# A change to a kernel

A Trainium2 kernel in raw Bass. Each change is traced through the code before it is run; then its result is given, and at the end why.

## The inputs

From the reference program:

~~~python
kernel_name = 'mk_gnn_preln_d1_gnn_r8_af5081'
_drawn_inputs = setup_inputs
def setup_inputs(seed: int=0):
    np.random.seed(seed)
    _w = jnp.asarray
    def _rec_inputs():
        import jax
        import jax.numpy as jnp
        _gk = jax.random.key(seed)
        x = -0.000202 + 1 * jax.random.normal(jax.random.fold_in(_gk, 1), (12500, 128), jnp.float32)
        src = jax.random.randint(jax.random.fold_in(_gk, 2), (200000,), 0, 12500, jnp.int32)
        dst = jax.random.randint(jax.random.fold_in(_gk, 3), (200000,), 0, 12500, jnp.int32)
        _o = jnp.argsort(dst, stable=True)
        src = src[_o]
        dst = dst[_o]
        return (x, src, dst)
    x, src, dst = _rec_inputs()
    def _L0_gnn_setup():
        import jax, jax.numpy as jnp
        import numpy as np
        N, E, F, H, L = (6250, 75000, 128, 128, 5)
        key = jax.random.key(seed)
        ks = jax.random.split(key, 16)
        s = 1.0 / np.sqrt(H)
        u = lambda k, shape: jax.random.uniform(k, shape, jnp.float32, -s, s)
        return {'x': jax.random.normal(ks[0], (N, F), jnp.float32), 'edge_index': jax.random.randint(ks[1], (2, E), 0, N, jnp.int64), 'enc_w1': u(ks[2], (H, F)), 'enc_b1': u(ks[3], (H,)), 'enc_w2': u(ks[4], (H, H)), 'enc_b2': u(ks[5], (H,)), 'conv_w': u(ks[6], (L, H, H)), 'gru_wih': u(ks[7], (3 * H, H)), 'gru_whh': u(ks[8], (3 * H, H)), 'gru_bih': u(ks[9], (3 * H,)), 'gru_bhh': u(ks[10], (3 * H,)), 'dec_w1': u(ks[11], (H, H)), 'dec_b1': u(ks[12], (H,)), 'dec_w2': u(ks[13], (F, H)), 'dec_b2': u(ks[14], (F,))}
    _L0_gnn_all = _L0_gnn_setup()
    _L0_gnn_in = {k: v for k, v in _L0_gnn_all.items() if k in ('enc_w1', 'enc_b1', 'enc_w2', 'enc_b2', 'conv_w', 'gru_wih', 'gru_whh', 'gru_bih', 'gru_bhh', 'dec_w1', 'dec_b1', 'dec_w2', 'dec_b2')}
    del _L0_gnn_all
    return {'x': x, 'src': src, 'dst': dst, 'L0_gnn_enc_w1': _L0_gnn_in['enc_w1'], 'L0_gnn_enc_b1': _L0_gnn_in['enc_b1'], 'L0_gnn_enc_w2': _L0_gnn_in['enc_w2'], 'L0_gnn_enc_b2': _L0_gnn_in['enc_b2'], 'L0_gnn_conv_w': _L0_gnn_in['conv_w'], 'L0_gnn_gru_wih': _L0_gnn_in['gru_wih'], 'L0_gnn_gru_whh': _L0_gnn_in['gru_whh'], 'L0_gnn_gru_bih': _L0_gnn_in['gru_bih'], 'L0_gnn_gru_bhh': _L0_gnn_in['gru_bhh'], 'L0_gnn_dec_w1': _L0_gnn_in['dec_w1'], 'L0_gnn_dec_b1': _L0_gnn_in['dec_b1'], 'L0_gnn_dec_w2': _L0_gnn_in['dec_w2'], 'L0_gnn_dec_b2': _L0_gnn_in['dec_b2']}
def setup_inputs(seed=0):
    import zlib
    import numpy as np
    out = dict(_drawn_inputs(seed))
    spreads = {}
    factors = {'L0_gnn_enc_w1': 3.444,
     'L0_gnn_enc_b1': 5.835,
     'L0_gnn_enc_w2': 3.867,
     'L0_gnn_enc_b2': 9.198,
     'L0_gnn_conv_w': 4.2,
     'L0_gnn_gru_wih': 2.715,
     'L0_gnn_gru_whh': 21.298,
     'L0_gnn_gru_bih': 200.0,
     'L0_gnn_gru_bhh': 200.0,
     'L0_gnn_dec_b1': 8.0,
     'L0_gnn_dec_b2': 4.985}
    for name, (base, spread) in spreads.items():
        noise = np.random.default_rng([zlib.crc32(name.encode()), seed]).standard_normal(out[name].shape)
        drawn = base * np.exp(spread * noise) if base else spread * noise
        out[name] = jnp.asarray(drawn.astype(out[name].dtype))
    for name, factor in factors.items():
        out[name] = (out[name] * factor).astype(out[name].dtype)
    return out
~~~

## The kernel

This version passes the check below. Parts that the changes do not touch are left out, as marked.

~~~python
from contextlib import ExitStack
import concourse.bass as bass
from concourse import mybir
P = 128
F32 = mybir.dt.float32
BF16 = mybir.dt.bfloat16
FP16 = mybir.dt.float16
FP8 = mybir.dt.float8e4
I32 = mybir.dt.int32
ALU = mybir.AluOpType
ACT = mybir.ActivationFunctionType
AX_X = mybir.AxisListType.X
N_NODES = 12500
N_EDGES = 200000
LAYERS = 5
H = 128
EPS = 1e-5
CHUNK = 512
J = CHUNK // P
CHUNKS = -(-N_NODES // CHUNK)
LAST = CHUNKS - 1
LAST_J = -(-(N_NODES - LAST * CHUNK) // P)
NODES_PAD = LAST * CHUNK + LAST_J * P
BLOCKS = NODES_PAD // P
TILES = -(-N_EDGES // P)
GT = 8
GROUPS = -(-TILES // GT)
GROUP_NODES = NODES_PAD // GROUPS
TILE_NODES = GROUP_NODES // GT
MARGIN = 64
TILE_WINDOW = TILE_NODES + 2 * MARGIN
WINDOW = GROUP_NODES + 2 * MARGIN
OLD = WINDOW - GROUP_NODES
STEPS = CHUNK // GROUP_NODES
ITER_TILES = STEPS * GT
TAIL_GROUPS = GROUPS - LAST * STEPS
SLOTS = 4
TILE_COLS = CHUNKS * ITER_TILES
AGG_COLS = (GROUPS - 1) * GROUP_NODES + WINDOW
QUARTER = 96
HALF = 2 * QUARTER
STRIP = 2 * HALF
STRIPS = LAST // 2
DENSE = STRIPS * STRIP
DENSE_CHUNKS = DENSE // CHUNK
BURST = DENSE_CHUNKS + STRIPS
SUB = 16
SUBS = HALF // SUB
Q_SUBS = QUARTER // SUB
SUB_TILES = 4
ALL_SUBS = LAST * SUBS
KEYS = BLOCKS * SUB
PIECES = 4
PARTS = STEPS
SPLITS = 3
COUNT_SCALE = 0.25
SQUARES_LIMIT = (16 * COUNT_SCALE) ** 2
PICK = SUB_TILES * 3
FIRST_COLS = -(-TILE_COLS // P)
def cuts(n, parts):
    return [(n * i + parts - 1) // parts for i in range(parts + 1)]
PIECE_AT = cuts(BLOCKS, PIECES)
PART_AT = cuts(BLOCKS, PARTS)
PART_BLOCKS = max(b - a for a, b in zip(PART_AT, PART_AT[1:]))
PIECE_BLOCKS = max(b - a for a, b in zip(PIECE_AT, PIECE_AT[1:]))
assert GROUP_NODES * GROUPS == NODES_PAD and GROUPS % SLOTS == 0 and STEPS == 2 * SLOTS and TAIL_GROUPS == SLOTS
assert MARGIN + NODES_PAD <= AGG_COLS and MARGIN <= GROUP_NODES and TILE_NODES * GT == GROUP_NODES
assert DENSE_CHUNKS * CHUNK == DENSE and KEYS < 2048 and PIECE_BLOCKS * SUB <= CHUNK and SUBS % 2 == 0
assert STEPS * (LAST - BURST) == LAST and SUB_TILES * P * COUNT_SCALE < 240
W_ENC1, W_ENC2, W_IH, W_HH, W_DEC1, W_DEC2, W_CONV = 0, 1, 2, 5, 8, 9, 10
W_BLOCKS = W_CONV + LAYERS
B_ENC1, B_ENC2, B_IH, B_HH, B_DEC1 = 0, 1, 2, 5, 8
B_COLS = 9
R, Z, N = 0, 1, 2
DUMP_ROWS = P
G_STEPS = 10
N_LOADS = 7
PREP_LIMITS, PREP_OUTSIDE, PREP_STATS, PREP_BUILD = 9, 14, 25, 38
KEY_STEPS = 5
def tiles_of(c, s):
    return min(GT, TILES - (c * STEPS + s) * GT) if isinstance(c, int) else GT
def wait(engine, semaphore, value):
    if not isinstance(value, int) or value > 0:
        engine.wait_ge(semaphore, value)
class Counts:
    def __init__(self, layer, dense):
        self.layer, self.dense = layer, dense
        self.v = layer * CHUNKS
        skip = DENSE_CHUNKS * STEPS - 1
        self.group = layer * GROUPS - (skip * layer if dense else 0)
        first = DENSE_CHUNKS - 1
# ... lines 92 to 97 left out
        before = total * self.layer - (skipped * self.layer if self.dense else 0)
# ... lines 99 to 101 left out
def gnn(nc, x, src, dst, dst_next, firsts, weights, biases, dec_b2, out):
    table = [nc.dram_tensor(f"table{i}", (NODES_PAD, H), F32, kind="Internal").ap() for i in range(2)]
    states = nc.dram_tensor("states", (CHUNKS, P, CHUNK), F32, kind="Internal").ap()
    adjacency = nc.dram_tensor("adjacency", (4 * STRIPS, P, BLOCKS * QUARTER // 2), BF16, kind="Internal").ap()
    sums = nc.dram_tensor("sums", (NODES_PAD + DUMP_ROWS, H), F32, kind="Internal").ap()
    def chunk_rows(rows, c, j):
        if j == J:
            return rows[0:LAST * CHUNK, :].rearrange("(c j p) f -> c p j f", p=P, j=J)[c, :, :, :]
        return rows[LAST * CHUNK:NODES_PAD, :].rearrange("(j p) f -> p j f", p=P)
    def by_tile(tile, j):
        return tile[:, 0:j * H].rearrange("p (j f) -> p j f", f=H)
    ctx = ExitStack()
    with ctx:
        def sb(name, shape, dt=F32):
            return ctx.enter_context(nc.sbuf_tensor(name, shape, dt))
        def ps(name):
            return ctx.enter_context(nc.psum_tensor(name, [P, CHUNK], F32))
        def sem(name):
            return ctx.enter_context(nc.semaphore(name))
        agg = sb("agg", [P, AGG_COLS])
# ... lines 122 to 142 left out
        h_old = [sb("h_old0", [P, CHUNK]), sb("h_old1", [P, CHUNK])]
        gate_r = sb("gate_r", [P, CHUNK])
        gate_z = sb("gate_z", [P, CHUNK])
        pre_n = sb("pre_n", [P, CHUNK])
        gate_n = sb("gate_n", [P, CHUNK])
        diff = sb("diff", [P, CHUNK])
        h_new = sb("h_new", [P, CHUNK])
        table_stage = sb("table_stage", [P, CHUNK])
        x_stage = sb("x_stage", [P, CHUNK])
        relu_h, decT, out_stage = gate_r, diff, table_stage
        m_in = [table_stage, x_stage]
        mean = sb("mean", [P, BLOCKS])
        rstd = sb("rstd", [P, BLOCKS])
# ... lines 156 to 215 left out
        r_ps, z_ps, hn_ps, in_ps = ps("r_ps"), ps("z_ps"), ps("hn_ps"), ps("in_ps")
# ... lines 217 to 245 left out
        agg_added = sem("agg_added")
        h_loaded = [sem("h_loaded0"), sem("h_loaded1")]
# ... lines 248 to 250 left out
        gru = sem("gru")
# ... lines 252 to 270 left out
        strip_out = sem("strip_out")
# ... lines 272 to 291 left out
        def wblock(k):
            return w[:, k * H:(k + 1) * H]
# ... lines 294 to 303 left out
                with engine.Else():
                    for layer in range(1, LAYERS):
                        dense(Counts(layer, True))
        def old_state(k, c, paired):
            if not paired:
                return 0, 16 * (k.v + c + 1)
            evens, odds = (CHUNKS + 1) // 2, CHUNKS // 2
            return (c % 2, 16 * ((CHUNKS + (k.layer - 1) * evens if c % 2 == 0 else (k.layer - 1) * odds) + c // 2 + 1))
        @block.sync
        def _(sp):
            sp.dma_start(x_rows[:, 0:NODES_PAD].rearrange("p (k f) -> p k f", f=H),
                         x.rearrange("(k p) f -> p k f", p=P)).then_inc(x_loaded, 16)
            def store_state(u, c, j, ready, count):
                sp.wait_ge(ready, count)
                sp.dma_start(states[c, :, 0:j * P], h_new[:, 0:j * P]).then_inc(state_stored, 16)
            def store_table(t, u, c, j):
                sp.wait_ge(table_out, u + 1)
                sp.dma_start(chunk_rows(table[t], c, j), by_tile(table_stage, j)).then_inc(table_stored, 16)
            def store_out(c, j):
                wait(sp, out_ready, c)
                sp.dma_start(by_tile(x_stage, j), chunk_rows(x, c, j)).then_inc(x_again, 16)
                sp.wait_ge(out_ready, c + 1)
                sp.dma_start(chunk_rows(out, c, j), by_tile(out_stage, j)).then_inc(out_stored, 16)
            def encoded(c, j):
                store_state(c, c, j, h0_ready, c + 1)
                store_table(0, c, c, j)
# ... lines 330 to 332 left out
            def load_old(v, c, j, buffer, used):
                wait(sp, gru, 5 * (v - used) + 3)
                sp.dma_start(h_old[buffer][:, 0:j * P], states[c, :, 0:j * P]).then_inc(h_loaded[buffer], 16)
            def finish(layer, v, c, j):
                if layer < LAYERS - 1:
                    store_state(v + CHUNKS, c, j, gru, 5 * v + 5)
                    store_table((layer + 1) % 2, v + CHUNKS, c, j)
                else:
                    store_out(c, j)
            def pick(c, u):
                for q in range(u * Q_SUBS, (u + 1) * Q_SUBS):
                    first = sp.value_load(start_i[0:1, bass.ds(c * SUBS + q, 1)], min_val=0, max_val=TILE_COLS - SUB_TILES)
                    sp.dma_start(picked[:, q * PICK:(q + 1) * PICK],
                                 edge_info[:, bass.ds(first * 3, PICK)]).then_inc(picked_loaded[u], 16)
            def store_quarter(c, u):
                sp.wait_ge(adj_out, (c * 2 + (u + 1)) * (Q_SUBS * PIECES))
# ... lines 349 to 382 left out
            def dense(k):
                def load_part(i, p):
                    wait(sp, part_used, (k.layer - 1) * STRIPS * PARTS + i * PARTS + (p - 1))
                    a, e = PART_AT[p], PART_AT[p + 1]
                    rows = adjacency.rearrange("(i h) p e -> i p h e", h=4)[i, :, :, a * QUARTER // 2:e * QUARTER // 2]
                    sp.dma_start(strip_part[:, p % 2, :, 0:(e - a) * QUARTER].bitcast(BF16), rows).then_inc(part_loaded[p % 2], 16)
# ... lines 389 to 396 left out
                    sp.wait_ge(adj_stored[u], 16 * LAST)
                load_part(0, 0)
                load_part(0, 1)
                rows = list(range(CHUNKS))
                each = -(-CHUNKS // (PARTS - 1))
                for p in range(2, PARTS + 1):
                    for c in rows[(p - 2) * each:(p - 1) * each]:
                        load_rows(c, J if c < LAST else LAST_J)
                    if p < PARTS:
                        load_part(0, p)
                with sp.Fori(1, STRIPS) as i:
                    for p in range(PARTS):
                        load_part(i, p)
                v = k.v
                load_old(v, 0, J, 0, 1)
                load_old(v + 1, 1, J, 1, 2)
                with sp.Fori(0, (LAST - 2) // 2) as i:
                    for odd in range(2):
                        c = i * 2 + odd
                        finish(k.layer, c + v, c, J)
                        load_old(c + (v + 2), c + 2, J, odd, 2)
                finish(k.layer, v + LAST - 2, LAST - 2, J)
                load_old(v + LAST, LAST, LAST_J, 0, 2)
                finish(k.layer, v + LAST - 1, LAST - 1, J)
                finish(k.layer, v + LAST, LAST, LAST_J)
            def general():
                def one_chunk(layer, c, j):
                    v = c + layer * CHUNKS
                    wait(sp, gru, 5 * (v - 1) + 3)
                    sp.sem_inc(turns[3], 1)
                    wait(sp, g_turned, v)
                    sp.dma_start(h_old[0][:, 0:j * P], states[c, :, 0:j * P]).then_inc(h_loaded[0], 16)
                    sp.dma_start(by_tile(sum_rows, j), chunk_rows(sums[0:NODES_PAD, :], c, j)).then_inc(g_rows, 16)
                    finish(layer, v, c, j)
                for layer in range(LAYERS):
                    sp.wait_ge(state_stored, 16 * CHUNKS * (layer + 1))
                    sp.wait_ge(g_zeros, layer + 1)
                    sp.dma_start(sums.rearrange("(p r) f -> p (r f)", p=P), agg[:, 0:NODES_PAD + DUMP_ROWS]).then_inc(g_cleared, 16)
                    sp.wait_ge(g_scattered, 16 * TILES * (layer + 1))
                    one_chunk(layer, 0, J)
                    with sp.Fori(1, LAST) as c:
                        one_chunk(layer, c, J)
                    one_chunk(layer, LAST, LAST_J)
# ... lines 440 to 494 left out
            def dense(k):
                pool.wait_ge(table_stored, 16 * CHUNKS * (k.layer + 1))
                gather_half(k, DENSE_CHUNKS - 1, 1, [STEPS - 1])
                with pool.Fori(DENSE_CHUNKS, LAST) as c:
                    both_halves(k, c)
                tail(k)
            def general():
                def one_tile(layer, t):
                    wait(pool, g_scattered, 16 * (layer * TILES + t))
                    pool.sem_inc(turns[0], 1)
                    nc.gpsimd.tensor_copy(tile_src[:, :], src_all[:, bass.ds(t, 1)]).then_inc(g_src, 1)
                    pool.wait_ge(g_src, layer * TILES + t + 1)
                    pool.sem_inc(turns[0], 1)
                    nc.gpsimd.indirect_dma_start(tile_messages, None, table[layer % 2],
                                                 bass.IndirectOffsetOnAxis(ap=tile_src[:, 0:1], axis=0)).then_inc(g_gathered, 16)
                    pool.wait_ge(g_step, G_STEPS * (layer * TILES + t + 1))
                    pool.sem_inc(turns[0], 1)
                    nc.gpsimd.indirect_dma_start(sums, bass.IndirectOffsetOnAxis(ap=tile_index[:, 0:1], axis=0),
                                                 tile_sums, None, compute_op=ALU.add).then_inc(g_scattered, 16)
                for layer in range(LAYERS):
                    pool.wait_ge(table_stored, 16 * CHUNKS * (layer + 1))
                    pool.wait_ge(g_cleared, 16 * (layer + 1))
                    one_tile(layer, 0)
                    with pool.Fori(1, TILES) as t:
                        one_tile(layer, t)
# ... lines 520 to 527 left out
        def _(act):
# ... lines 529 to 551 left out
            def gates(v, j):
                n = j * P
                act.wait_ge(gates_ps, 4 * v + 1)
                wait(act, gru, 5 * v)
                nc.scalar.activation(gate_r[:, 0:n], r_ps[:, 0:n], ACT.Sigmoid, bias=b_rz[:, R:R + 1]).then_inc(gates_rz, 1)
                act.wait_ge(gates_ps, 4 * v + 2)
                nc.scalar.activation(gate_z[:, 0:n], z_ps[:, 0:n], ACT.Sigmoid, bias=b_rz[:, Z:Z + 1]).then_inc(gates_rz, 1)
            def candidate(v, j):
                n = j * P
                act.wait_ge(gru, 5 * v + 2)
                nc.scalar.activation(gate_n[:, 0:n], pre_n[:, 0:n], ACT.Tanh, bias=b[:, B_IH + N:B_IH + N + 1]).then_inc(cand, 1)
            def make_table(v, c, j):
                n = j * P
                act.wait_ge(table_sum, v + (CHUNKS + 1))
                act.wait_ge(table_stored, 16 * (v + CHUNKS))
                nc.scalar.activation(table_stage[:, 0:n], table_ps[:, 0:n], ACT.Copy).then_inc(table_out, 1)
            def decode(v, c, j):
                n = j * P
                act.wait_ge(gru, 5 * v + 5)
                wait(act, dec1_done, c)
                nc.scalar.activation(relu_h[:, 0:n], h_new[:, 0:n], ACT.Relu).then_inc(relu_ready, 1)
                act.wait_ge(dec1_done, c + 1)
                wait(act, dec2_done, c)
                nc.scalar.activation(decT[:, 0:n], table_ps[:, 0:n], ACT.Relu, bias=b[:, B_DEC1:B_DEC1 + 1]).then_inc(decT_ready, 1)
                act.wait_ge(dec_biased, c + 1)
                nc.scalar.activation(out_stage[:, 0:n], out_stage[:, 0:n], ACT.Sigmoid).then_inc(dec_sig, 1)
            def chunk(layer, v, c, j):
                gates(v, j)
                candidate(v, j)
                (make_table if layer < LAYERS - 1 else decode)(v, c, j)
            def all_chunks(layer):
                v = layer * CHUNKS
                with act.Fori(0, LAST) as c:
                    chunk(layer, c + v, c, J)
                chunk(layer, v + LAST, LAST, LAST_J)
# ... lines 587 to 622 left out
            def dense(k):
                def split(n, c, odd, j):
                    rows = bass.ds(c * J, j)
                    act.wait_ge(m_loaded[odd], loads_of(k, c, odd))
                    wait(act, part_used, (k.layer - 1) * STRIPS * PARTS)
                    nc.scalar.activation(parts[:, rows, 0, :], by_tile(m_in[odd], j), ACT.Copy).then_inc(split_act, 1)
                    act.wait_ge(split_dve, 2 * n + 1)
                    nc.scalar.activation(parts[:, rows, 1, :], by_tile(diff, j), ACT.Copy).then_inc(split_act, 1)
                n = (k.layer - 1) * CHUNKS
                with act.Fori(0, LAST // 2) as i:
                    split(i * 2 + n, i * 2, 0, J)
                    split(i * 2 + (n + 1), i * 2 + 1, 1, J)
                split(n + LAST, LAST, 0, LAST_J)
                with act.Fori(0, STRIPS) as i:
                    act.wait_ge(part_used, (i + ((k.layer - 1) * STRIPS + 1)) * PARTS)
                    nc.scalar.activation(agg[:, bass.ds(i * STRIP + MARGIN, STRIP)], strip_ps[:, 0:STRIP], ACT.Copy,
                                         scale=1 / COUNT_SCALE).then_inc(strip_out, 1)
                all_chunks(k.layer)
            def general():
                for layer in range(LAYERS):
                    all_chunks(layer)
            choose(act, general, gathering, dense)
        @block.vector
        def _(dve):
# ... lines 647 to 749 left out
            def select_next(k, c, s, end):
                if s + 1 < STEPS:
                    if not (isinstance(c, int) and c == LAST and s + 1 >= end):
                        select(k, c, s + 1)
                else:
                    stage(k, c + 1)
                    select(k, c + 1, 0)
            def add(k, c, s, first=False):
                at = c * CHUNK + s * GROUP_NODES
                g = c * STEPS + (k.group + s)
                part = agg_ps[s % 2]
                dve.wait_ge(summed, g + 1)
                wait(dve, agg_added, 2 * g)
                cols = agg[:, bass.ds(at, OLD)]
                if first:
                    ops.tensor_copy(cols, part[:, 0:OLD]).then_inc(agg_added, 1)
                else:
                    ops.tensor_tensor(cols, cols, part[:, 0:OLD], ALU.add).then_inc(agg_added, 1)
                ops.tensor_copy(agg[:, bass.ds(at + OLD, GROUP_NODES)], part[:, OLD:WINDOW]).then_inc(agg_added, 1)
            def gru_step(layer, v, j, h, i_n):
                n = j * P
                dve.wait_ge(gates_rz, 2 * v + 1)
                dve.wait_ge(gates_ps, 4 * v + 3)
                wait(dve, cand, v)
                ops.scalar_tensor_tensor(out=pre_n[:, 0:n], in0=hn_ps[:, 0:n], scalar=b[:, B_HH + N:B_HH + N + 1],
                                         in1=gate_r[:, 0:n], op0=ALU.add, op1=ALU.mult).then_inc(gru, 1)
                dve.wait_ge(gru, 5 * v + 1)
                dve.wait_ge(gates_ps, 4 * v + 4)
                ops.tensor_tensor(pre_n[:, 0:n], pre_n[:, 0:n], i_n[:, 0:n], ALU.add).then_inc(gru, 1)
                dve.wait_ge(cand, v + 1)
                if layer == LAYERS - 1:
                    wait(dve, dec2_done, v - layer * CHUNKS)
                ops.tensor_tensor(diff[:, 0:n], h[:, 0:n], gate_n[:, 0:n], ALU.subtract).then_inc(gru, 1)
                dve.wait_ge(gru, 5 * v + 3)
                dve.wait_ge(gates_rz, 2 * v + 2)
                ops.tensor_tensor(diff[:, 0:n], diff[:, 0:n], gate_z[:, 0:n], ALU.mult).then_inc(gru, 1)
                dve.wait_ge(gru, 5 * v + 4)
                if layer < LAYERS - 1:
                    dve.wait_ge(table_sum, v + CHUNKS)
                    dve.wait_ge(state_stored, 16 * (v + CHUNKS))
                else:
                    dve.wait_ge(state_stored, 16 * CHUNKS * LAYERS)
                    dve.wait_ge(table_sum, CHUNKS * LAYERS)
                    wait(dve, relu_ready, v - layer * CHUNKS)
                ops.tensor_tensor(h_new[:, 0:n], diff[:, 0:n], gate_n[:, 0:n], ALU.add).then_inc(gru, 1)
            def decode(c, j):
                n = j * P
                dve.wait_ge(dec2_done, c + 1)
                wait(dve, out_stored, 16 * c)
                b2 = b2_all[:, :].rearrange("p (a f) -> p a f", a=1).broadcast_to([P, j, H])
                ops.tensor_tensor(by_tile(out_stage, j), by_tile(dec_ps, j), b2, ALU.add).then_inc(dec_biased, 1)
                dve.wait_ge(dec_sig, c + 1)
                dve.wait_ge(x_again, 16 * (c + 1))
                ops.tensor_tensor(out_stage[:, 0:n], out_stage[:, 0:n], x_stage[:, 0:n], ALU.add).then_inc(out_ready, 1)
# ... lines 804 to 872 left out
            def dense(k):
                layer = k.layer
                last_layer = layer == LAYERS - 1
                def split(c, j):
                    n = (layer - 1) * CHUNKS + c
                    rows = slice(c * J, c * J + j)
                    dve.wait_ge(split_act, 2 * n + 1)
                    wait(dve, split_dve, 2 * n)
                    ops.tensor_tensor(by_tile(diff, j), by_tile(m_in[c % 2], j), parts[:, rows, 0, :], ALU.subtract).then_inc(split_dve, 1)
                    dve.wait_ge(split_dve, 2 * n + 1)
                    dve.wait_ge(split_act, 2 * n + 2)
                    ops.tensor_tensor(parts[:, rows, 2, :], by_tile(diff, j), parts[:, rows, 1, :], ALU.subtract).then_inc(split_dve, 1)
# ... lines 885 to 892 left out
                        split(c, J if c < LAST else LAST_J)
                    select_next(k, c0, s, STEPS)
                    add(k, c0, s)
                with dve.Fori(c0 + 1, BURST) as c:
                    for s in range(STEPS):
                        select_next(k, c, s, STEPS)
                        add(k, c, s)
                def burst(c, start, end):
                    for s in range(STEPS):
                        select_next(k, c, s, STEPS)
                        if s < end:
                            gru_step(layer, start + s + k.v, J, h_old[s % 2], in_ps)
                        add(k, c, s)
                        if s < end and last_layer:
                            decode(start + s, J)
                if BURST < LAST - 1:
                    with dve.Fori(0, LAST - 1 - BURST) as i:
                        burst(i + BURST, i * STEPS, STEPS)
                burst(LAST - 1, LAST - STEPS, STEPS - 1)
                for s in range(TAIL_GROUPS):
                    select_next(k, LAST, s, TAIL_GROUPS)
                    add(k, LAST, s)
                    if s == 1:
                        gru_step(layer, k.v + LAST - 1, J, h_old[(LAST - 1) % 2], in_ps)
                    if s == 2 and last_layer:
                        decode(LAST - 1, J)
                gru_step(layer, k.v + LAST, LAST_J, h_old[LAST % 2], in_ps)
                if last_layer:
                    decode(LAST, LAST_J)
            def general():
# ... lines 923 to 964 left out
        def _(pe):
# ... lines 966 to 1009 left out
            def sum_group(k, c, s):
                g = c * STEPS + (k.group + s)
                slot = s % SLOTS
                n_tiles = tiles_of(c, s)
                pe.wait_ge(gathered[slot], k.gathered(c, s))
                pe.wait_ge(selected, g + 1)
                wait(pe, agg_added, 2 * (g - 1))
                for t in range(n_tiles):
                    at = t * TILE_NODES
                    last = mm(agg_ps[s % 2][:, at:at + TILE_WINDOW], messages[:, slot, t, :], selection[:, s % 2, t, :],
                              start=(t == 0), stop=(t == n_tiles - 1), skip_group_check=True)
                if n_tiles < GT:
                    at = n_tiles * TILE_NODES
                    last = mm(agg_ps[s % 2][:, at + MARGIN:WINDOW], messages[:, slot, 0, :], no_selection[:, at + MARGIN:WINDOW],
                              start=False, stop=True, skip_group_check=True)
                last.then_inc(summed, 1)
            def gates(v, c, j, complete, h, h_ready, in_bank):
                n = j * P
                a = agg[:, bass.ds(c * CHUNK + MARGIN, n)]
                pe.wait_ge(*complete)
                pe.wait_ge(*h_ready)
                wait(pe, gates_rz, 2 * v)
                wait(pe, cand, v)
                for gate, bank in ((R, r_ps), (Z, z_ps)):
                    mm(bank[:, 0:n], wblock(W_HH + gate), h[:, 0:n], start=True, stop=False)
                    mm(bank[:, 0:n], wblock(W_IH + gate), a, start=False, stop=True).then_inc(gates_ps, 1)
                mm(hn_ps[:, 0:n], wblock(W_HH + N), h[:, 0:n], start=True, stop=True).then_inc(gates_ps, 1)
                if in_bank is r_ps:
                    pe.wait_ge(gates_rz, 2 * v + 1)
                mm(in_bank[:, 0:n], wblock(W_IH + N), a, start=True, stop=True).then_inc(gates_ps, 1)
            def make_table(layer, v, c, j):
                pe.wait_ge(gru, 5 * v + 5)
                pe.wait_ge(table_out, v + CHUNKS)
                rows_of(table_ps, h_new, wblock(W_CONV + layer + 1), j).then_inc(table_sum, 1)
            def decode_first(c, j):
                n = j * P
                pe.wait_ge(relu_ready, c + 1)
                wait(pe, decT_ready, c)
                mm(table_ps[:, 0:n], wblock(W_DEC1), relu_h[:, 0:n], start=True, stop=True).then_inc(dec1_done, 1)
            def decode_second(c, j):
                pe.wait_ge(decT_ready, c + 1)
                wait(pe, dec_biased, c)
                rows_of(dec_ps, decT, wblock(W_DEC2), j).then_inc(dec2_done, 1)
            def finish(layer, v, c, j):
                if layer < LAYERS - 1:
                    make_table(layer, v, c, j)
                else:
                    decode_first(c, j)
                    decode_second(c, j)
# ... lines 1059 to 1076 left out
            def gathering(k, build):
# ... lines 1078 to 1105 left out
                if build:
                    pe.wait_ge(regular_sum, 2)
                    for i in range(3):
                        last = mm(agg_ps[0][0:1, 0:1], irregular[:, i:i + 1], ones_all[:, 0:1], start=(i == 0), stop=(i == 2))
                    last.then_inc(regular_sum, 1)
                finish(k.layer, v, LAST, LAST_J)
            def dense(k):
                layer = k.layer
                def sum_strip(i, p):
                    n = (layer - 1) * STRIPS * PARTS + i * PARTS + p
                    a, e = PART_AT[p], PART_AT[p + 1]
                    pe.wait_ge(part_loaded[p % 2], 16 * ((layer - 1) * STRIPS * PARTS // 2 + p // 2 + 1) + i * (16 * PARTS // 2))
                    pe.wait_ge(split_dve, 2 * ((layer - 1) * CHUNKS + -(-e // J)))
                    if p == 0:
                        wait(pe, strip_out, (layer - 1) * STRIPS + i)
                        pe.wait_ge(gru, 5 * k.v)
                    pe.sem_inc(turns[2], 1)
                    for block in range(a, e):
                        counts = strip_part[:, p % 2, :, (block - a) * QUARTER:(block - a + 1) * QUARTER]
                        for part in range(SPLITS):
                            last = mm(strip_ps[:, 0:STRIP].rearrange("f (h d) -> f h d", h=4), parts[:, block, part, :], counts,
                                      start=(block == 0 and part == 0), stop=(block == BLOCKS - 1 and part == SPLITS - 1))
                    last.then_inc(part_used, 1)
                def chunk_gates(c, j, odd, complete):
                    evens, odds = (CHUNKS + 1) // 2, CHUNKS // 2
                    before = (layer - 1) * odds if odd else CHUNKS + (layer - 1) * evens
                    ready = c * 8 + (16 * (before + 1) - 8 * odd)
                    gates(c + k.v, c, j, complete, h_old[odd], (h_loaded[odd], ready), in_ps)
                strips = (strip_out, layer * STRIPS)
                sum_group(k, DENSE_CHUNKS - 1, STEPS - 1)
                with pe.Fori(0, STRIPS) as i:
                    for s in range(STEPS):
                        sum_group(k, i + DENSE_CHUNKS, s)
                        sum_strip(i, s)
                chunk_gates(0, J, 0, strips)
                def burst(c, start, end):
                    for s in range(STEPS):
                        sum_group(k, c, s)
                        if s < end:
                            chunk_gates(start + s + 1, J, (s + 1) % 2, after(c))
                        if s <= end:
                            finish(layer, start + s + k.v, start + s, J)
                def after(c):
                    return (agg_added, 2 * (c * STEPS) + 2 * (k.group + 1))
                if BURST < LAST - 1:
                    with pe.Fori(0, LAST - 1 - BURST) as i:
                        burst(i + BURST, i * STEPS, STEPS)
                burst(LAST - 1, LAST - STEPS, STEPS - 2)
                for s in range(TAIL_GROUPS):
                    sum_group(k, LAST, s)
                    if s == 1:
                        chunk_gates(LAST - 1, J, (LAST - 1) % 2, after(LAST))
                    if s == 2:
                        finish(layer, k.v + LAST - 1, LAST - 1, J)
                chunk_gates(LAST, LAST_J, LAST % 2, (agg_added, 2 * (k.group + GROUPS)))
                finish(layer, k.v + LAST, LAST, LAST_J)
            def general():
                def one_tile(layer, t):
                    number = layer * TILES + t
                    pe.wait_ge(g_step, G_STEPS * number + 2)
                    mm(agg_ps[0][:, 0:P], ones_all[:, :], tile_diag, start=True, stop=True).then_inc(g_product, 1)
                    pe.wait_ge(g_step, G_STEPS * number + 3)
                    pe.wait_ge(g_gathered, 16 * (number + 1))
                    mm(agg_ps[1][:, 0:H], tile_equal, tile_messages, start=True, stop=True).then_inc(g_product, 1)
                def one_chunk(layer, c, j):
                    v = layer * CHUNKS + c
                    pe.wait_ge(g_rows, 16 * (v + 1))
                    wait(pe, g_agg, v)
                    for t in range(j):
                        last = nc.tensor.transpose(agg_ps[0][:, t * P:(t + 1) * P], sum_rows[:, t * H:(t + 1) * H], identity[:, :])
                    last.then_inc(g_turned, 1)
                    gates(v, c, j, (g_agg, v + 1), h_old[0], (h_loaded[0], 16 * (v + 1)), r_ps)
                    finish(layer, v, c, j)
                for layer in range(LAYERS):
                    one_tile(layer, 0)
                    with pe.Fori(1, TILES) as t:
                        one_tile(layer, t)
                    one_chunk(layer, 0, J)
                    with pe.Fori(1, LAST) as c:
                        one_chunk(layer, c, J)
                    one_chunk(layer, LAST, LAST_J)
            choose(pe, general, gathering, dense)
N_CONSTS = 12
def kernel(x, src, dst, L0_gnn_enc_w1, L0_gnn_enc_b1, L0_gnn_enc_w2, L0_gnn_enc_b2, L0_gnn_conv_w, L0_gnn_gru_wih,
# ... lines 1190 to 1218 left out
    aps = [nc.dram_tensor(f"in_{k}", a.shape, mybir.dt.from_np(a.dtype), kind="ExternalInput").ap() for k, a in arrays.items()]
    out = nc.dram_tensor("out", (NODES_PAD, H), F32, kind="ExternalOutput").ap()
# ... lines 1221 to 1224 left out
~~~

## The check

Each version is built for the chip and then run in the instruction-level simulator with its race detector on. The run must end, and the outputs must be finite and agree with the reference within bounds. A version can fail by a data race, a semaphore race, a deadlock, NaN or inf, wrong values, a read of memory that it has not written, or a refusal by the build. The simulator fills memory that was never written with NaN and refuses most reads of bytes that still belong to an earlier tile. The race detector takes semaphore waits and drains, with what follows from them, as order. Queue order serves between TensorE's matmuls and transposes, except in the row-tile case below; on another engine it does not order a compute instruction's write after an earlier compute instruction's read, whatever the distance. It also counts as data races, when nothing orders them, two engines on one PSUM bank and 32-partition quadrant, reads included; two matmuls from different row tiles of one tiling mode into one bank and quadrant; and two Pool instructions in which different Q7 cores both read or both write the same 16 partitions, the cores being counted from each operand's start partition. A wait on an engine's compute instruction covers its earlier compute instructions. Most reads of SBUF or PSUM bytes last written under another tensor's name are refused, padding included.

## Change 1, to the kernel above

~~~diff
--- before.py
+++ after.py
@@ -44,6 +44,11 @@
 DENSE = STRIPS * STRIP
 DENSE_CHUNKS = DENSE // CHUNK
 BURST = DENSE_CHUNKS + STRIPS
+EARLY = STRIP * (STRIPS - 1) // CHUNK
+LAG = STRIPS - EARLY
+BURST_GROUPS = (0, 1, 2, 4, 5, 6)
+BURSTS = LAST - 1 - BURST
+REST = LAST - 1 - EARLY - BURSTS * len(BURST_GROUPS)
 SUB = 16
 SUBS = HALF // SUB
 Q_SUBS = QUARTER // SUB
@@ -66,7 +71,8 @@
 assert GROUP_NODES * GROUPS == NODES_PAD and GROUPS % SLOTS == 0 and STEPS == 2 * SLOTS and TAIL_GROUPS == SLOTS
 assert MARGIN + NODES_PAD <= AGG_COLS and MARGIN <= GROUP_NODES and TILE_NODES * GT == GROUP_NODES
 assert DENSE_CHUNKS * CHUNK == DENSE and KEYS < 2048 and PIECE_BLOCKS * SUB <= CHUNK and SUBS % 2 == 0
-assert STEPS * (LAST - BURST) == LAST and SUB_TILES * P * COUNT_SCALE < 240
+assert EARLY % 2 == 0 and len(BURST_GROUPS) % 2 == 0 and 0 < REST < STEPS and LAG > 0 and LAST % 2 == 0
+assert SUB_TILES * P * COUNT_SCALE < 240
 W_ENC1, W_ENC2, W_IH, W_HH, W_DEC1, W_DEC2, W_CONV = 0, 1, 2, 5, 8, 9, 10
 W_BLOCKS = W_CONV + LAYERS
 B_ENC1, B_ENC2, B_IH, B_HH, B_DEC1 = 0, 1, 2, 5, 8
@@ -149,7 +155,7 @@
         h_new = sb("h_new", [P, CHUNK])
         table_stage = sb("table_stage", [P, CHUNK])
         x_stage = sb("x_stage", [P, CHUNK])
-        relu_h, decT, out_stage = gate_r, diff, table_stage
+        relu_h, decT, out_stage = gate_n, diff, table_stage
         m_in = [table_stage, x_stage]
         mean = sb("mean", [P, BLOCKS])
         rstd = sb("rstd", [P, BLOCKS])
@@ -304,11 +310,15 @@
                 with engine.Else():
                     for layer in range(1, LAYERS):
                         dense(Counts(layer, True))
-        def old_state(k, c, paired):
-            if not paired:
-                return 0, 16 * (k.v + c + 1)
-            evens, odds = (CHUNKS + 1) // 2, CHUNKS // 2
-            return (c % 2, 16 * ((CHUNKS + (k.layer - 1) * evens if c % 2 == 0 else (k.layer - 1) * odds) + c // 2 + 1))
+        def old_loads(k, c, buffer):
+            turns_of = (LAST - EARLY) // 2
+            if buffer == 0:
+                before = CHUNKS + (k.layer - 1) * (EARLY + turns_of + 1)
+                return c * 8 + (16 * (before + EARLY + 1) - 8 * EARLY)
+            return c * 8 + (16 * ((k.layer - 1) * turns_of + 1) - 8 * (EARLY + 1))
+        def early_loads(k, c):
+            before = CHUNKS + (k.layer - 1) * (EARLY + (LAST - EARLY) // 2 + 1)
+            return c * 16 + 16 * (before + 1)
         @block.sync
         def _(sp):
             sp.dma_start(x_rows[:, 0:NODES_PAD].rearrange("p (k f) -> p k f", f=H),
@@ -319,9 +329,10 @@
             def store_table(t, u, c, j):
                 sp.wait_ge(table_out, u + 1)
                 sp.dma_start(chunk_rows(table[t], c, j), by_tile(table_stage, j)).then_inc(table_stored, 16)
-            def store_out(c, j):
+            def load_x(c, j):
                 wait(sp, out_ready, c)
                 sp.dma_start(by_tile(x_stage, j), chunk_rows(x, c, j)).then_inc(x_again, 16)
+            def store_out(c, j):
                 sp.wait_ge(out_ready, c + 1)
                 sp.dma_start(chunk_rows(out, c, j), by_tile(out_stage, j)).then_inc(out_stored, 16)
             def encoded(c, j):
@@ -338,6 +349,7 @@
                     store_state(v + CHUNKS, c, j, gru, 5 * v + 5)
                     store_table((layer + 1) % 2, v + CHUNKS, c, j)
                 else:
+                    load_x(c, j)
                     store_out(c, j)
             def pick(c, u):
                 for q in range(u * Q_SUBS, (u + 1) * Q_SUBS):
@@ -397,26 +409,40 @@
                     sp.wait_ge(adj_stored[u], 16 * LAST)
                 load_part(0, 0)
                 load_part(0, 1)
-                rows = list(range(CHUNKS))
                 each = -(-CHUNKS // (PARTS - 1))
-                for p in range(2, PARTS + 1):
-                    for c in rows[(p - 2) * each:(p - 1) * each]:
+                for p in range(1, PARTS + 1):
+                    for c in range(0 if p == 1 else p * each - each, min(CHUNKS, p * each)):
                         load_rows(c, J if c < LAST else LAST_J)
-                    if p < PARTS:
+                    if 2 <= p < PARTS:
                         load_part(0, p)
-                with sp.Fori(1, STRIPS) as i:
+                v = k.v
+                last_layer = k.layer == LAYERS - 1
+                if LAG > 1:
+                    with sp.Fori(1, LAG) as i:
+                        for p in range(PARTS):
+                            load_part(i, p)
+                with sp.Fori(0, EARLY) as c:
+                    load_old(c + v, c, J, 0, 1)
                     for p in range(PARTS):
-                        load_part(i, p)
-                v = k.v
-                load_old(v, 0, J, 0, 1)
-                load_old(v + 1, 1, J, 1, 2)
-                with sp.Fori(0, (LAST - 2) // 2) as i:
+                        load_part(c + LAG, p)
+                        if p == 5:
+                            if last_layer:
+                                load_x(c, J)
+                            else:
+                                store_state(c + (v + CHUNKS), c, J, gru, (c + v) * 5 + 5)
+                    if last_layer:
+                        store_out(c, J)
+                    else:
+                        store_table((k.layer + 1) % 2, c + (v + CHUNKS), c, J)
+                load_old(v + EARLY, EARLY, J, 0, 1)
+                load_old(v + EARLY + 1, EARLY + 1, J, 1, 2)
+                with sp.Fori(0, (LAST - 2 - EARLY) // 2) as i:
                     for odd in range(2):
-                        c = i * 2 + odd
+                        c = i * 2 + (EARLY + odd)
+                        load_old(c + (v + 2), c + 2, J, odd, 2)
                         finish(k.layer, c + v, c, J)
-                        load_old(c + (v + 2), c + 2, J, odd, 2)
+                load_old(v + LAST, LAST, LAST_J, 0, 2)
                 finish(k.layer, v + LAST - 2, LAST - 2, J)
-                load_old(v + LAST, LAST, LAST_J, 0, 2)
                 finish(k.layer, v + LAST - 1, LAST - 1, J)
                 finish(k.layer, v + LAST, LAST, LAST_J)
             def general():
@@ -565,16 +591,24 @@
                 act.wait_ge(table_sum, v + (CHUNKS + 1))
                 act.wait_ge(table_stored, 16 * (v + CHUNKS))
                 nc.scalar.activation(table_stage[:, 0:n], table_ps[:, 0:n], ACT.Copy).then_inc(table_out, 1)
-            def decode(v, c, j):
+            def relu_state(v, c, j):
                 n = j * P
                 act.wait_ge(gru, 5 * v + 5)
                 wait(act, dec1_done, c)
                 nc.scalar.activation(relu_h[:, 0:n], h_new[:, 0:n], ACT.Relu).then_inc(relu_ready, 1)
+            def relu_first(c, j):
+                n = j * P
                 act.wait_ge(dec1_done, c + 1)
                 wait(act, dec2_done, c)
                 nc.scalar.activation(decT[:, 0:n], table_ps[:, 0:n], ACT.Relu, bias=b[:, B_DEC1:B_DEC1 + 1]).then_inc(decT_ready, 1)
+            def sigmoid_out(c, j):
+                n = j * P
                 act.wait_ge(dec_biased, c + 1)
                 nc.scalar.activation(out_stage[:, 0:n], out_stage[:, 0:n], ACT.Sigmoid).then_inc(dec_sig, 1)
+            def decode(v, c, j):
+                relu_state(v, c, j)
+                relu_first(c, j)
+                sigmoid_out(c, j)
             def chunk(layer, v, c, j):
                 gates(v, j)
                 candidate(v, j)
@@ -633,11 +667,36 @@
                     split(i * 2 + n, i * 2, 0, J)
                     split(i * 2 + (n + 1), i * 2 + 1, 1, J)
                 split(n + LAST, LAST, 0, LAST_J)
-                with act.Fori(0, STRIPS) as i:
+                def strip_sums(i):
                     act.wait_ge(part_used, (i + ((k.layer - 1) * STRIPS + 1)) * PARTS)
                     nc.scalar.activation(agg[:, bass.ds(i * STRIP + MARGIN, STRIP)], strip_ps[:, 0:STRIP], ACT.Copy,
                                          scale=1 / COUNT_SCALE).then_inc(strip_out, 1)
-                all_chunks(k.layer)
+                with act.Fori(0, LAG) as i:
+                    strip_sums(i)
+                with act.Fori(0, EARLY) as c:
+                    chunk(k.layer, c + k.v, c, J)
+                    strip_sums(c + LAG)
+                last_layer = k.layer == LAYERS - 1
+                def overlapped(v, c, j, next_j, first=False):
+                    candidate(v, j)
+                    if last_layer:
+                        relu_state(v, c, j)
+                        if not first:
+                            sigmoid_out(c - 1, J)
+                    if next_j:
+                        gates(v + 1, next_j)
+                    if last_layer:
+                        relu_first(c, j)
+                    else:
+                        make_table(v, c, j)
+                gates(k.v + EARLY, J)
+                overlapped(k.v + EARLY, EARLY, J, J, first=True)
+                with act.Fori(EARLY + 1, LAST - 1) as c:
+                    overlapped(c + k.v, c, J, J)
+                overlapped(k.v + LAST - 1, LAST - 1, J, LAST_J)
+                overlapped(k.v + LAST, LAST, LAST_J, 0)
+                if last_layer:
+                    sigmoid_out(LAST, LAST_J)
             def general():
                 for layer in range(LAYERS):
                     all_chunks(layer)
@@ -893,30 +952,44 @@
                         split(c, J if c < LAST else LAST_J)
                     select_next(k, c0, s, STEPS)
                     add(k, c0, s)
-                with dve.Fori(c0 + 1, BURST) as c:
+                if LAG > 1:
+                    with dve.Fori(c0 + 1, c0 + LAG) as c:
+                        for s in range(STEPS):
+                            select_next(k, c, s, STEPS)
+                            add(k, c, s)
+                with dve.Fori(0, EARLY) as early:
+                    c = early + (c0 + LAG)
                     for s in range(STEPS):
                         select_next(k, c, s, STEPS)
                         add(k, c, s)
-                def burst(c, start, end):
+                        if s == 2:
+                            gru_step(layer, early + k.v, J, h_old[0], r_ps)
+                        if s == 6 and last_layer:
+                            decode(early, J)
+                def late(c, j, buffer, first=False):
+                    gru_step(layer, c + k.v, j, h_old[buffer], in_ps)
+                    if last_layer and not first:
+                        decode(c - 1, J)
+                def burst(c, start, groups, first=False):
                     for s in range(STEPS):
                         select_next(k, c, s, STEPS)
-                        if s < end:
-                            gru_step(layer, start + s + k.v, J, h_old[s % 2], in_ps)
                         add(k, c, s)
-                        if s < end and last_layer:
-                            decode(start + s, J)
-                if BURST < LAST - 1:
-                    with dve.Fori(0, LAST - 1 - BURST) as i:
-                        burst(i + BURST, i * STEPS, STEPS)
-                burst(LAST - 1, LAST - STEPS, STEPS - 1)
+                        if s in groups:
+                            t = groups.index(s)
+                            late(start + t, J, t % 2, first=first and t == 0)
+                n = len(BURST_GROUPS)
+                if BURSTS > 0:
+                    burst(BURST, EARLY, BURST_GROUPS, first=True)
+                if BURSTS > 1:
+                    with dve.Fori(1, BURSTS) as i:
+                        burst(i + BURST, i * n + EARLY, BURST_GROUPS)
+                burst(LAST - 1, EARLY + BURSTS * n, tuple(range(REST)), first=BURSTS == 0)
                 for s in range(TAIL_GROUPS):
                     select_next(k, LAST, s, TAIL_GROUPS)
                     add(k, LAST, s)
                     if s == 1:
-                        gru_step(layer, k.v + LAST - 1, J, h_old[(LAST - 1) % 2], in_ps)
-                    if s == 2 and last_layer:
-                        decode(LAST - 1, J)
-                gru_step(layer, k.v + LAST, LAST_J, h_old[LAST % 2], in_ps)
+                        late(LAST - 1, J, 1)
+                late(LAST, LAST_J, 0)
                 if last_layer:
                     decode(LAST, LAST_J)
             def general():
@@ -1023,7 +1096,7 @@
                     last = mm(agg_ps[s % 2][:, at + MARGIN:WINDOW], messages[:, slot, 0, :], no_selection[:, at + MARGIN:WINDOW],
                               start=False, stop=True, skip_group_check=True)
                 last.then_inc(summed, 1)
-            def gates(v, c, j, complete, h, h_ready, in_bank):
+            def gates(v, c, j, complete, h, h_ready, in_bank, later=False):
                 n = j * P
                 a = agg[:, bass.ds(c * CHUNK + MARGIN, n)]
                 pe.wait_ge(*complete)
@@ -1034,6 +1107,11 @@
                     mm(bank[:, 0:n], wblock(W_HH + gate), h[:, 0:n], start=True, stop=False)
                     mm(bank[:, 0:n], wblock(W_IH + gate), a, start=False, stop=True).then_inc(gates_ps, 1)
                 mm(hn_ps[:, 0:n], wblock(W_HH + N), h[:, 0:n], start=True, stop=True).then_inc(gates_ps, 1)
+                if not later:
+                    gate_n_input(v, c, j, in_bank)
+            def gate_n_input(v, c, j, in_bank):
+                n = j * P
+                a = agg[:, bass.ds(c * CHUNK + MARGIN, n)]
                 if in_bank is r_ps:
                     pe.wait_ge(gates_rz, 2 * v + 1)
                 mm(in_bank[:, 0:n], wblock(W_IH + N), a, start=True, stop=True).then_inc(gates_ps, 1)
@@ -1111,6 +1189,7 @@
                 finish(k.layer, v, LAST, LAST_J)
             def dense(k):
                 layer = k.layer
+                last_layer = layer == LAYERS - 1
                 def sum_strip(i, p):
                     n = (layer - 1) * STRIPS * PARTS + i * PARTS + p
                     a, e = PART_AT[p], PART_AT[p + 1]
@@ -1126,39 +1205,70 @@
                             last = mm(strip_ps[:, 0:STRIP].rearrange("f (h d) -> f h d", h=4), parts[:, block, part, :], counts,
                                       start=(block == 0 and part == 0), stop=(block == BLOCKS - 1 and part == SPLITS - 1))
                     last.then_inc(part_used, 1)
-                def chunk_gates(c, j, odd, complete):
-                    evens, odds = (CHUNKS + 1) // 2, CHUNKS // 2
-                    before = (layer - 1) * odds if odd else CHUNKS + (layer - 1) * evens
-                    ready = c * 8 + (16 * (before + 1) - 8 * odd)
-                    gates(c + k.v, c, j, complete, h_old[odd], (h_loaded[odd], ready), in_ps)
-                strips = (strip_out, layer * STRIPS)
+                def chunk_gates(c, j, buffer, complete):
+                    gates(c + k.v, c, j, complete, h_old[buffer], (h_loaded[buffer], old_loads(k, c, buffer)), in_ps)
+                def after(c):
+                    return (agg_added, 2 * (c * STEPS) + 2 * (k.group + 1))
                 sum_group(k, DENSE_CHUNKS - 1, STEPS - 1)
-                with pe.Fori(0, STRIPS) as i:
+                with pe.Fori(0, LAG) as i:
                     for s in range(STEPS):
                         sum_group(k, i + DENSE_CHUNKS, s)
                         sum_strip(i, s)
-                chunk_gates(0, J, 0, strips)
-                def burst(c, start, end):
+                with pe.Fori(0, EARLY) as c:
+                    for s in range(STEPS):
+                        sum_group(k, c + (DENSE_CHUNKS + LAG), s)
+                        if s == 1:
+                            gates(c + k.v, c, J, (strip_out, c + ((layer - 1) * STRIPS + LAG)), h_old[0],
+                                  (h_loaded[0], early_loads(k, c)), r_ps, later=True)
+                        if s == 2:
+                            gate_n_input(c + k.v, c, J, r_ps)
+                        if s == 4:
+                            if last_layer:
+                                decode_first(c, J)
+                            else:
+                                make_table(layer, c + k.v, c, J)
+                        if s == 5 and last_layer:
+                            decode_second(c, J)
+                        sum_strip(c + LAG, s)
+                chunk_gates(EARLY, J, 0, (strip_out, layer * STRIPS))
+                def late(c, j, buffer, first=False, gates_of=None):
+                    if last_layer and not first:
+                        decode_second(c - 1, J)
+                    if gates_of is not None:
+                        chunk_gates(c + 1, J, 1 - buffer, after(gates_of))
+                    if last_layer:
+                        decode_first(c, j)
+                    else:
+                        make_table(layer, c + k.v, c, j)
+                def burst(c, start, groups, first=False, last=False):
                     for s in range(STEPS):
                         sum_group(k, c, s)
-                        if s < end:
-                            chunk_gates(start + s + 1, J, (s + 1) % 2, after(c))
-                        if s <= end:
-                            finish(layer, start + s + k.v, start + s, J)
-                def after(c):
-                    return (agg_added, 2 * (c * STEPS) + 2 * (k.group + 1))
-                if BURST < LAST - 1:
-                    with pe.Fori(0, LAST - 1 - BURST) as i:
-                        burst(i + BURST, i * STEPS, STEPS)
-                burst(LAST - 1, LAST - STEPS, STEPS - 2)
+                        if s in groups:
+                            t = groups.index(s)
+                            more = not (last and t == len(groups) - 1)
+                            late(start + t, J, t % 2, first=first and t == 0, gates_of=c if more else None)
+                n = len(BURST_GROUPS)
+                if BURSTS > 0:
+                    burst(BURST, EARLY, BURST_GROUPS, first=True)
+                if BURSTS > 1:
+                    with pe.Fori(1, BURSTS) as i:
+                        burst(i + BURST, i * n + EARLY, BURST_GROUPS)
+                burst(LAST - 1, EARLY + BURSTS * n, tuple(range(REST)), first=BURSTS == 0, last=True)
                 for s in range(TAIL_GROUPS):
                     sum_group(k, LAST, s)
                     if s == 1:
-                        chunk_gates(LAST - 1, J, (LAST - 1) % 2, after(LAST))
+                        if last_layer:
+                            decode_second(LAST - 2, J)
+                        chunk_gates(LAST - 1, J, 1, after(LAST))
                     if s == 2:
-                        finish(layer, k.v + LAST - 1, LAST - 1, J)
-                chunk_gates(LAST, LAST_J, LAST % 2, (agg_added, 2 * (k.group + GROUPS)))
-                finish(layer, k.v + LAST, LAST, LAST_J)
+                        if last_layer:
+                            decode_first(LAST - 1, J)
+                        else:
+                            make_table(layer, k.v + LAST - 1, LAST - 1, J)
+                chunk_gates(LAST, LAST_J, 0, (agg_added, 2 * (k.group + GROUPS)))
+                late(LAST, LAST_J, 0)
+                if last_layer:
+                    decode_second(LAST, LAST_J)
             def general():
                 def one_tile(layer, t):
                     number = layer * TILES + t
~~~

### Trace

1. Hunks in order.
- Constants EARLY, LAG, BURST_GROUPS, BURSTS, REST, and asserts.
- `relu_h` moves from `gate_r` to `gate_n`.
- `old_state` is replaced by `old_loads` and `early_loads`, counts on `h_loaded[0/1]`.
- SP: `load_x` is split from `store_out`. `load_rows` moves earlier against `load_part`. A new EARLY loop covers `h_old[0]`, parts and stores, and `load_old` now precedes `finish`.
- ACT: `decode` is cut in three. `strip_sums` is interleaved with early chunks, and `overlapped` follows.
- DVE: early `gru_step` uses `r_ps`; `late` puts `decode(c - 1)` after `gru_step(c)`, with `add` first.
- PE: `gates` may defer `gate_n_input`. Early chunks sit between strips, then come `late`, new bursts and a new tail.

2. Constants. CHUNKS=25, LAST=24, LAST_J=2, STEPS=8, GROUPS=196, TAIL_GROUPS=4, STRIP=384, STRIPS=12, DENSE_CHUNKS=9, BURST=21. EARLY=384*11//512=8, LAG=4, BURSTS=2, REST=24-1-8-12=3. All new asserts hold. Gathered chunks are 9..12 in the LAG part, 13..20 early, 21 and 22 bursts, 23 the last burst, 24 the tail. PE and DVE agree on this.

3. Are agg columns ready for early chunks? Chunk c needs ceil((c+1)*512/384) strips: 2, 3, 4, 6, 7, 8, 10, 11 for c=0..7. The wait `c + ((layer - 1) * STRIPS + LAG)` gives 4..11. Each covers its need. Chunk 8 ends at node 4608 and waits for all 12.

4. Are late chunks' columns ready? Burst 21 opens gates 9..14, burst 22 opens 15..20, burst 23 opens 21 and 22. Chunk 22 ends at column 11840. `after(23)` requires group 184, whose successor writes from 11840 on. Chunk 23 ends at 12352, and `after(24)` meets it. Closed by `2 * (c * STEPS) + 2 * (k.group + 1)`.

5. `h_loaded` counts. Buffer 0 receives 25 loads in layer 0, then 8+9=17 per dense layer; the formula gives EARLY+8+1=17. At c=8 `old_loads` gives 16*(before+9), at c=10 16 more, both right. Buffer 1 takes 9,11..23, eight loads, and c=9 gives 16*((layer-1)*8+1). Early c gives 16*(before+1+c). All agree. A load into a buffer waits `5 * (v - used) + 3`, past the DVE read of the old state.

6. `load_rows` order: each=4. Now rows 0..3 and 4..7 come before part 2, 8..11 before part 3, and so on to row 24 before part 7. Part p still waits for p-1 uses. Part sums need ceil(e/4) = 4,7,10,13,16,19,22,25 split chunks. Rows are issued no later than before relative to parts. The DVE split placement and the waits inside `load_rows` are left out, so that side rests unjudged.

7. Does `gate_n` as `relu_h` race? The Relu write waits `gru, 5 * v + 5`, after both DVE reads of gate_n. The next candidate overwrites gate_n only after `relu_first` waited `dec1_done, c + 1`, the PE read. This holds in `decode` and in `overlapped`. gate_r, written earlier now by gates(v+1), waits `gru, 5 * v` of the next v, after its DVE reader.

8. Early cycle, c=0. PE s=1 gates wait for strip_out base+4, which ACT did before `chunk`. PE s=2 writes r_ps after gates_rz 2v+1. DVE s=2 runs gru_step. PE s=4 waits gru 5v+5 (or relu_ready). SP has issued part 5 before blocking at p==5, so sum_strip at s=4 can proceed. ACT then does `strip_sums(4)`, which PE needs at the next s=0. In the last layer PE s=5 gives dec2, DVE s=6 decodes, and x was loaded at p=5. The middle trip c=4 and last c=7 repeat this with shifted counts. r_ps is rewritten after cand v, which implies gru 5(v-1)+2, the DVE read. No cycle.

9. x_stage overwritten by early `load_x` after its use as m_in[1]? SP has passed a part_used wait whose PE instructions came after `split_dve` for all 25 chunks, and those DVE splits followed the ACT reads. Ordered.

10. Late phase, non-last layer, c=8: PE runs chunk_gates(9) then make_table(8); ACT runs candidate(8), gates(9), make_table(8). Gates(9) on ACT waits gru 5v of chunk 9, that is gru_step(8) complete. DVE has that after add at s=0. At c=22 PE issues make_table(22) with no dependence on ACT's table of 22, then reaches the tail and chunk_gates(23). ACT waits there for gates and is served. No cycle.

11. Last layer, a middle trip c=15. PE order: decode_second(14), chunk_gates(16), decode_first(15). ACT order: candidate(15), relu_state(15), sigmoid_out(14), gates(16), relu_first(15). decode_second(14) needs `decT_ready` 15 from relu_first(14), which ACT runs after gates(15). PE issued chunk_gates(15) in late(14), ahead. So the rule on which progress rests is that chunk_gates(c+1) precedes decode_second(c) on PE.

12. Does that rule hold at the seam to the tail? At burst 23, c=22 has t=2, `last=True`, so `more` is false and `gates_of=None`. PE issues decode_second(21) and decode_first(22), no gates. Then sum_group for 23's steps 3..7 and tail s=0, 1. At s==1:
`if last_layer: decode_second(LAST - 2, J)` and only then `chunk_gates(LAST - 1, J, 1, after(LAST))`.
decode_second(22) executes `pe.wait_ge(decT_ready, c + 1)`, value 23. The 23rd increment is relu_first(22) on ACT.

13. Where is ACT? `act.Fori(EARLY + 1, LAST - 1)` includes c=22 with next_j=J. Its overlapped(22) runs `gates(v + 1, next_j)`, that is gates(23), before relu_first(22). gates(23) starts with `act.wait_ge(gates_ps, 4 * v + 1)` for chunk 23's v. That increment comes only from PE's chunk_gates(23), queued behind decode_second(22). PE waits on ACT and ACT on PE. Can another increment raise either semaphore? In this path decT_ready comes only from relu_first, once per chunk, and gates_ps only from gates and gate_n_input, four per chunk. Neither can run ahead. The cycle stands on every schedule.

14. Remaining places. Chunk 24: PE issues chunk_gates(24) before late(24)'s decode_second(23), so the rule holds there. `old_state` is removed; no printed line calls it, and left-out lines cannot be judged. SP's `load_old` before `finish` serves chunk_gates(c+2) before store_out(c). The `choose` conditions are partly left out, but its dense branch loops layers 1 to 4, and layer 4 is the last one.

15. Forecast: races, counts and column readiness close where visible. The certain fault is the cycle in layer 4 at the tail's s==1 between decode_second(22) on PE and gates(23) on ACT, so the run should stop without ending.

Verdict before the run: it deadlocks (chance of passing: 4 in 100).

### Result

The version deadlocked.

~~~text
DeadlockException: Deadlock detected!
simulate(): machine quiescent with 5 timeline(s) still parked — deadlock:
  Core 0: ACT waits for PE, PE waits for ACT.
  The program has branches, so an instruction said to be still to come may never run.
  Core 0: ACT is stuck at I-9249 (RegisterAlu, just before kernel.py:582): gates_ps (Sem133) is 492 and must be >= 493. PE I-28865 (Matmult, kernel.py:1108) would add 1, but comes 8 instructions after I-28855, where PE is stuck; 7 more instructions would add to it.
  Core 0: PE is stuck at I-28855 (EventSemaphore, just before kernel.py:1053): decT_ready (Sem163) is 22 and must be >= 23. ACT I-9260 (Activation, kernel.py:603) adds 1 on each pass of its loop, and ACT is stuck in that loop at I-9249; 2 more instructions would add to it.
  Core 0: PL is stuck at I-28930 (EventSemaphore): barrier_Pool_Activation_PE_DVE_SP_gather (Sem96) is 0 and must be >= 4. SP I-28927 (Drain, just after kernel.py:337) would add 1, but comes 7 instructions after I-2793, where SP is stuck; 3 more instructions would add to it.
  Core 0: SP is stuck at I-2793 (DMACopy, kernel.py:337): out_ready (Sem168) is 22 and must be >= 23. DVE I-18943 (TensorTensor, kernel.py:862) would add 1, but comes 14 instructions after I-18922, where DVE is stuck; 2 more instructions would add to it.
  Core 0: DVE is stuck at I-18922 (EventSemaphore, just before kernel.py:833): gates_rz (Sem134) is 246 and must be >= 247. ACT I-9251 (Activation, kernel.py:582) adds 1 on each pass of its loop, and ACT is stuck in that loop at I-9249; 3 more instructions would add to it.
~~~

## Trying a fix

Steps 12 and 13 already found this: `gates_ps` 492, needed 493, is ACT in `gates` of chunk 23 (v = 123, 4 * 123 + 1). `decT_ready` 22, needed 23, is PE in `decode_second(22)` at the tail's s == 1, ahead of `chunk_gates(23)`.

~~~diff
--- before.py
+++ after.py
@@ -1258,7 +1258,7 @@
                     sum_group(k, LAST, s)
                     if s == 1:
+                        chunk_gates(LAST - 1, J, 1, after(LAST))
                         if last_layer:
                             decode_second(LAST - 2, J)
-                        chunk_gates(LAST - 1, J, 1, after(LAST))
                     if s == 2:
                         if last_layer:
~~~

With `chunk_gates(23)` first, ACT passes `gates(23)` and reaches `relu_first(22)`, which frees `decode_second(22)`. The gates need only `cand`, `gates_rz`, the state load and the add of tail group 0, none of which waits for that decode. DVE's `gru_step(23)` gets `dec2_done` 23 before it overwrites `diff`. Chunk 24 already keeps this order. What remains is a fault in the last chunks or in the output values, which the stopped run never reached. Chance of passing: 88 in 100.

The patched version passed the check.

The pass confirms that the run ends and that layer 4's last chunks and the outputs agree; the patched version was not run on a chip. The patch cures the fault. Only `chunk_gates(LAST - 1, ...)` and `decode_second(LAST - 2, J)` change places, as successive calls of `late` already order them (`chunk_gates(c + 1)` in the call for c, `decode_second(c)` in the next), so no overlap and no part of the change is given up. In layers 1 to 3 PE's order is unchanged. The printed code shows no other place to mend.

## Why change 1 failed

The deciding rule comes from the code: each engine's waits block what follows in its own program, so PE must issue `chunk_gates(c + 1)` before `decode_second(c)` once ACT's `overlapped` puts the next gates before `relu_first(c, j)`.

The passing kernel also ran a decode before `chunk_gates(LAST - 1, ...)`. It was safe because ACT's `chunk` finished each decode before the next chunk's gates.

A chip would hang too (not run); the Trainium skill's page on debugging hangs names unsatisfiable semaphore waits as a cause.

The trace in hindsight. Steps 11 to 13 decided it, and they hold: step 11 stated the order PE must keep, step 12 found the tail breaking it, and step 13 closed the cycle through ACT.

Step 6 left the DVE split placement and the waits inside `load_rows` unjudged, and step 14 did the same for unprinted callers of `old_state`. The pass of the patched version settles these for the check, since it differs from the failing version only in the tail's order.

To carry over. When one engine's program is changed to issue the next chunk's gates before finishing the current chunk, check at every seam between loop, last burst and tail that the partner engine issues the matching next-chunk work before it waits on the current chunk's remainder.
